# A change to a kernel

A Trainium2 kernel in raw Bass. Each change is traced through the code before it is run; then its result is given, and at the end why.

## The inputs

The reference program's inputs, by name, type and shape:

~~~text
L0_attn_x: float32 [16, 256, 256]
L0_attn_nu_log: float32 [32]
L0_attn_theta_log: float32 [32]
L0_attn_B_re: float32 [32, 256]
L0_attn_B_im: float32 [32, 256]
L0_attn_C_re: float32 [256, 32]
L0_attn_C_im: float32 [256, 32]
L0_attn_D: float32 [256]
L0_ffn_proj1: float32 [1024, 256]
L0_ffn_proj1_bias: float32 [1024]
L0_ffn_proj2: float32 [256, 1024]
L0_ffn_proj2_bias: float32 [256]
L0_ffn_gate_w: float32 [256, 8]
L1_attn_Wq: float32 [256, 3072]
L1_attn_Wkv_a: float32 [256, 128]
L1_attn_kv_norm_w: float32 [64]
L1_attn_Wkv_b: float32 [64, 4096]
L1_attn_Wo: float32 [2048, 256]
L1_ffn_base_w: float32 [256, 256]
L1_ffn_base_b: float32 [256]
L1_ffn_router_w: float32 [8, 256]
L1_ffn_router_b: float32 [8]
L1_ffn_lora_A: float32 [8, 256, 16]
L1_ffn_lora_B: float32 [8, 16, 256]
~~~

## The kernel

This version passes the check below. Parts that the changes do not touch are left out, as marked.

~~~python
from contextlib import ExitStack
import numpy as np
import concourse.bass as bass
from concourse import mybir
F32 = mybir.dt.float32
F32R = mybir.dt.float32r
I32 = mybir.dt.int32
ALU = mybir.AluOpType
ACT = mybir.ActivationFunctionType
AX = mybir.AxisListType
NB = 16
T = 256
D = 256
NH = 16
NT = NB * T // 128
NC = NB // 2
# ... lines 17 to 21 left out
class Program:
# ... lines 23 to 26 left out
        self.count = {}
        self.sems = {}
    def put(self, engine, name, waits, *instructions):
        step = 16 if engine == "D" else 1
        key = f"{name}_{engine}"
        if key not in self.sems:
            self.sems[key] = self.ctx.enter_context(self.nc.semaphore(key))
            self.count[key] = 0
        self.count[key] += step
        self.queue[engine].append((list(waits), instructions, key, step))
        return key, self.count[key]
    def run(self, engine, e):
        seen = {}
        for waits, instructions, key, step in self.queue[engine]:
# ... lines 41 to 47 left out
class Ring:
    def __init__(self, buffers):
        self.buffers = buffers
        self.readers = [[] for _ in buffers]
        self.n = 0
    def take(self):
        i = self.n % len(self.buffers)
        self.n += 1
        assert self.readers[i] is not None, "taken again before its readers were named"
        r, self.readers[i] = self.readers[i], None
        return i, self.buffers[i], r
    def free(self, i, *readers):
        self.readers[i] = list(readers)
class Turns:
    def __init__(self, count, first):
        self.count = count
# ... lines 64 to 70 stand in the diff
          baset, lorab, loraa, routert, out):
    ctx = ExitStack()
    with ctx:
        p = Program(nc, ctx)
        put = p.put
        def sb(name, shape, dt=F32, where=ctx):
            return where.enter_context(nc.sbuf_tensor(name, shape, dt))
        X = sb("X", [128, NT, D])
        CONST = sb("CONST", [128, 128 + 256 + 128 + 2])
# ... lines 80 to 84 left out
        sgn = CONST[:, 512:513]
        sgnc = CONST[:, 513:514]
        VEC = sb("VEC", [128, OFF_END])
        rope_c = sb("rope_c", [128, 2, 2, 32])
        rope_s = sb("rope_s", [128, 2, 2, 32])
# ... lines 90 to 96 left out
        stage = [sb(f"stage{i}", [128, 2048], F32, l0) for i in range(3)]
        stk = sb("stk", [128, 2, 512], F32, l0)
        w1h = sb("w1h", [128, 2, 1024], F32R, l0)
        w1l = sb("w1l", [128, 2, 1024], F32R, l0)
        w2h = sb("w2h", [128, 8, D], F32R, l0)
        w2l = sb("w2l", [128, 8, D], F32R, l0)
        bh = sb("bh", [128, 2, 128], F32R, l0)
        bl = sb("bl", [128, 2, 128], F32R, l0)
        B1 = sb("B1", [128, 8], F32, l0)
        RR = sb("RR", [128, D], F32, l0)
# ... lines 107 to 113 left out
        tsn = sb("tsn", [128, T], F32, l0)
        tci = sb("tci", [128, T], F32, l0)
        tsi = sb("tsi", [128, T], F32, l0)
        g1 = sb("g1", [128, T], F32, l0)
        g2 = sb("g2", [128, T], F32, l0)
        gs = sb("gs", [128, T], F32, l0)
        Z = [sb(f"Z{i}", [128, T], F32, l0) for i in range(2)]
        z0 = sb("z0", [128, 4, D], F32, l0)
        th0 = sb("th0", [128, 2, D], F32, l0)
        par = sb("par", [128, 64], F32, l0)
        pari = sb("pari", [128, 4], I32, l0)
        st0 = sb("st0", [128, 4, 6], F32, l0)
        mv0 = sb("mv0", [128, 4, 2], F32, l0)
        rs0 = sb("rs0", [128, 5, 4], F32, l0)
# ... lines 128 to 133 stand in the diff
        q2b = [sb(f"q2b{i}", [128, 4, 2, 32], F32, l1) for i in range(3)]
        SM = [sb(f"SM{i}", [128, 512], F32, l1) for i in range(3)]
        PP = [sb(f"PP{i}", [128, 512], F32, l1) for i in range(4)]
# ... lines 137 to 163 stand in the diff
            return put("D", name, waits, lambda e: e.dma_start(dst, src))
        d_x = [None] * NC
# ... lines 166 to 180 stand in the diff
            load_x(c)
        def split(waits, src, hi, lo, name):
            a = put("S", name + "h", waits, lambda e: e.activation(hi, src, ACT.Copy))
            b = put("V", name + "l", [*waits, a],
                    lambda e: e.tensor_tensor(lo, src, hi.bitcast(F32), ALU.subtract))
            return a, b
        def drain(steps):
            for _ in steps:
                pass
        def rsqrt(waits, v, eps, name, t, ti):
            half, y, a = t[:, 0, :], t[:, 4, :], t[:, 1, :]
            c = put("V", name, waits, lambda e: e.tensor_scalar(half, v, eps, None, ALU.add))
            c = put("V", name, [c], lambda e: e.tensor_scalar(
                ti, half.bitcast(I32), -0.5, 1597463007.0, ALU.mult, ALU.add))
            src = ti.bitcast(F32)
            yield
            for n in range(4):
                dst = y if n == 3 else t[:, 2 + n % 2, :]
                c = put("V", name, [c], lambda e, s=src: e.tensor_tensor(a, s, s, ALU.mult))
                c = put("V", name, [c], lambda e: e.tensor_tensor(a, a, half, ALU.mult))
                yield
                c = put("V", name, [c], lambda e: e.tensor_scalar(a, a, -0.5, 1.5, ALU.mult, ALU.add))
                c = put("V", name, [c], lambda e, s=src, d=dst: e.tensor_tensor(d, s, a, ALU.mult))
                src = dst
                yield
            return c
        def col(i, n=1):
            return par[:, i:i + n]
        def vp(c, f):
            return put("V", "par", c, f)
        def ts(dst, src, a, b, o1, o2=ALU.bypass):
            return lambda e: e.tensor_scalar(dst, src, a, b, o1, o2)
        def tt(dst, a, b, o):
            return lambda e: e.tensor_tensor(dst, a, b, o)
        MAGIC = 12582912.0
        LN2_HI, LN2_LO = 0.693145751953125, 1.42860682030941723212e-6
        INV_LN2 = 1.4426950408889634
        def exact_exp(c, src, dst, n, base):
            k, r, q, w = (col(base + n * i, n) for i in range(4))
            c = vp([*c], ts(r, src, -87.0, 88.0, ALU.max, ALU.min))
            c = vp([c], ts(k, r, INV_LN2, MAGIC, ALU.mult, ALU.add))
# ... lines 222 to 309 stand in the diff
        k_xn = [None] * NC
        k_xt = [None] * NC
        turned = [None] * NC
        def l0_norm(c):
            q = c % 2
            w = [d_x[c]]
            a = put("V", "bn", w + ([k_xn[c - 1]] if c else []),
                    *[lambda e, i=i: e.bn_stats(st0[:, i, :], X[:, 4 * c + i, :]) for i in range(4)])
            a = put("V", "bn", [a], *[lambda e, i=i: e.bn_aggr(mv0[:, i, :], st0[:, i, :]) for i in range(4)])
            yield
            a = yield from rsqrt([a], mv0[:, :, 1], LN_EPS, "ln0", rs0, ri0[:, :])
            k_xn[c] = put("V", "xn", [a, *xn_r[q]], *[
                lambda e, i=i: e.tensor_scalar(xn[q][:, i, :], X[:, 4 * c + i, :], mv0[:, i, 0:1],
                                               rs0[:, 4, i:i + 1], ALU.subtract, ALU.mult)
                for i in range(4)])
        def l0_turn(c, k):
            q = c % 2
            i, bk, free = tbank.take()
            t = put("T", "tx", [k_xn[c], d_const, *free], *[
                lambda e, j=j: e.transpose(bk[:, 128 * j:128 * j + 128],
                                           xn[q][:, j, 128 * k:128 * k + 128], ident) for j in range(4)])
            h, l = split([t, *xt_r[q]], bk[:, :], xh[q][:, k, :], xl[q][:, k, :], "xt")
            tbank.free(i, h, l)
            k_xt[c] = [h, l]
            turned[c] = [t]
        def three(dst, wh, wl, mh, ml, first, last, skip=False):
# ... lines 336 to 342 left out
        g_prev = []
        def l0_scan(c):
            nonlocal g_prev
            q = c % 2
            i, bk, free = ubank.take()
            m = []
            for k in range(2):
                m += three(bk[:, :], bh[:, k, :], bl[:, k, :], xh[q][:, k, :], xl[q][:, k, :], k == 0, k == 1)
            u = put("T", "bu", [*k_b, *k_xt[c], *free], *m)
            ks = []
# ... lines 353 to 365 stand in the diff
                r = slice(64 * b, 64 * b + 64)
                w = [a, *z_r[b]]
                put("V", "rot", w, lambda e, r=r, b=b: e.tensor_tensor(
                    Z[b][0:64, :], gs[r, :], tc[r, :], ALU.mult))
                zs.append(put("V", "rot", [], lambda e, r=r, b=b: e.tensor_tensor(
                    Z[b][64:128, :], gs[r, :], tsn[r, :], ALU.mult)))
            g_prev = [zs[-1]]
# ... lines 373 to 376 left out
        def l0_y(c, b):
# ... lines 378 to 385 left out
            g = put("G", "dx", [k_xn[c], d_vec, *turned[c]], lambda e: e.tensor_tensor(
                s0[:, 2 * b:2 * b + 2, :], s0[:, 2 * b:2 * b + 2, :], db, ALU.mult))
            v = put("V", "sy", [y, g], lambda e: e.tensor_tensor(
                s0[:, 2 * b:2 * b + 2, :], bk[:, :].rearrange("p (a d) -> p a d", a=2),
                s0[:, 2 * b:2 * b + 2, :], ALU.add))
# ... lines 391 to 397 left out
        def l0_up(c, hb):
            q = c % 2
            i, bk, free = fbank.take()
            m = []
            sl = slice(128 * hb, 128 * hb + 128)
# ... lines 403 to 409 stand in the diff
                hs[v][:, :], bk[:, :], ACT.Gelu, bias=B1[:, hb:hb + 1]))
            fbank.free(i, g)
            a, b = split([g, *h_r[r]], hs[v][:, :], hh[r][:, :], hl[r][:, :], "hs")
            hs_r[v] = [a, b]
            k_h[(c, hb)] = (r, a, b)
            return t
        z_free = []
        def l0_down(c, hb):
            nonlocal z_free
            r, a, b = k_h[(c, hb)]
            m = []
            for t in range(4):
                dst = obank[t // 2][:, 256 * (t % 2):256 * (t % 2) + 256]
                sl = slice(128 * t, 128 * t + 128)
# ... lines 424 to 430 stand in the diff
        def l0_out(c, t):
            nonlocal z_free, th_prev
            z_free = []
            s0 = xn[c % 2]
            for b in range(2):
                sl = slice(2 * b, 2 * b + 2)
                bb = VEC[:, OFF_B2:OFF_B2 + D].unsqueeze(1).broadcast_to([128, 2, D])
                z = put("V", "z0", [t, d_vec, *z_prev[b]], lambda e, b=b, sl=sl: e.tensor_tensor(
                    z0[:, sl, :], obank[b][:, :].rearrange("p (a d) -> p a d", a=2), bb, ALU.add))
                z_free.append(z)
            for b in range(2):
                sl = slice(2 * b, 2 * b + 2)
                xs = slice(4 * c + 2 * b, 4 * c + 2 * b + 2)
                th = put("S", "th0", [z_free[b], *th_prev], lambda e, sl=sl: e.activation(
                    th0[:, :, :], z0[:, sl, :], ACT.Tanh, scale=0.5))
                a = put("V", "x1", [th], lambda e, sl=sl: e.scalar_tensor_tensor(
                    z0[:, sl, :], th0[:, :, :], 1.0, z0[:, sl, :], ALU.add, ALU.mult))
                th_prev = [a]
                a = put("V", "x1", [a, s_tok[b]], lambda e, sl=sl: e.tensor_tensor(
                    s0[:, sl, :], s0[:, sl, :], z0[:, sl, :], ALU.mult))
                a = put("V", "x1", [a], lambda e, sl=sl, xs=xs: e.scalar_tensor_tensor(
                    X[:, xs, :], s0[:, sl, :], 0.5, X[:, xs, :], ALU.mult, ALU.add))
# ... lines 453 to 462 stand in the diff
            a = put("S", "wr", [d_wqr], lambda e: e.activation(
                wq_hi[:, :, :, 64:128], src, ACT.Copy, scale=-SCALE))
            b = put("V", "wr", [a], lambda e: e.scalar_tensor_tensor(
                wq_lo[:, :, :, 64:128], src, -SCALE, wq_hi[:, :, :, 64:128].bitcast(F32),
                ALU.mult, ALU.subtract))
            free2[2] = [a, b]
# ... lines 469 to 484 left out
            b = put("V", "wn", [t, a], lambda e: e.scalar_tensor_tensor(
                lo, src, -SCALE, hi.bitcast(F32), ALU.mult, ALU.subtract))
# ... lines 487 to 524 left out
        def rope_tables():
            toks = []
            for q in range(2):
                for j in range(2):
                    toks.append(put("G", "rt", [d_const], lambda e, q=q, j=j: e.tensor_copy(
                        rope_c[:, q, j, :], cosT[q])))
                    toks.append(put("G", "rt", [], lambda e, q=q, j=j: e.tensor_scalar(
                        rope_s[:, q, j, :], sinT[q], 1.0 if j == 0 else -1.0, 1.0, ALU.mult, ALU.mult)))
            return toks[-1]
        k_rt = rope_tables()
        fill = {
            (1, 1): w_rope,
            (1, 3): lambda: (load_nope(0), load_nope(1), load_m()),
            (2, 4): lambda: w_nope(0, 0), (2, 6): lambda: w_nope(0, 1),
            (3, 1): lambda: w_nope(1, 0), (3, 3): lambda: w_nope(1, 1),
            (3, 4): w_m,
            (3, 5): lambda: (load_o(0), load_o(1)),
# ... lines 542 to 610 stand in the diff
                                       for i in range(2)])
            yield
            a = yield from rsqrt([a], mv1[:, :, 1], LN_EPS, "ln1", rs1, ri1[:, :])
            k = put("V", "yn", [a, *r_yn.readers(b)], *[
                lambda e, i=i: e.tensor_scalar(yn[q][:, i, :], X[:, 2 * b + i, :], mv1[:, i, 0:1],
                                               rs1[:, 4, i:i + 1], ALU.subtract, ALU.mult)
                for i in range(2)])
            r_ln.free(b, k)
            B[b] = {"yn": k, "qt": {}}
        def l1_turn(b):
            q = b % 2
            i, bk, free = tb.take()
            t = put("T", "ty", [B[b]["yn"], *free], *[
                lambda e, k=k, j=j: e.transpose(bk[:, 256 * k + 128 * j:256 * k + 128 * j + 128],
                                                yn[q][:, j, 128 * k:128 * k + 128], ident)
                for k in range(2) for j in range(2)])
            src = bk[:, :].rearrange("p (k n) -> p k n", k=2)
            hi, lo = yh[b % 3][:, :, :], yl[b % 3][:, :, :]
            h = put("S", "yth", [t, *r_yx.readers(b)], lambda e: e.activation(hi, src, ACT.Copy))
            r_yn.free(b, t)
            def low():
                l = put("V", "ytl", [t, h, *r_yx.readers(b)],
                        lambda e: e.tensor_tensor(lo, src, hi.bitcast(F32), ALU.subtract))
                tb.free(i, h, l)
                B[b]["yt"] = [h, l]
            later(low)
        def l1_misc(b, t):
            nonlocal bs_free
            q = b % 2
            sl = slice(128 * t, 128 * t + 128)
# ... lines 641 to 646 left out
            c_ = put("S", "mi", [a, *r_mlt.readers(b)], lambda e: e.activation(
# ... lines 648 to 650 left out
            for k in range(2):
                m += three(bsk[:, 256 * t:256 * t + 256], yh[b % 3][:, k, sl], yl[b % 3][:, k, sl],
                           wm_hi[:, k, 264:520], wm_lo[:, k, 264:520], t == 0 and k == 0, False,
                           skip=True)
            put("T", "ba", bs_free if t == 0 else [], *m)
            B[b][("mi", t)] = c_
        def vk(c, f, name="kv"):
            return put("V", name, c, f)
        def l1_kv(b):
            q = b % 2
# ... lines 661 to 672 stand in the diff
            a = vk([a], lambda e: e.tensor_reduce(lv[:, 0, :], sq[:, :, :], AX.X, ALU.add))
            a = vk([a], lambda e: e.tensor_scalar(lv[:, 1, :], lv[:, 0, :], 1.0 / 64, None, ALU.mult))
            yield
            a = yield from rsqrt([a], lv[:, 1, :], RMS_EPS, "rms", rs2, ri2[:, :])
            kw = VEC[:, OFF_KW:OFF_KW + 64]
            a = put("V", "kvw", [a, *r_kv.readers(b)], *[
                lambda e, t=t: e.scalar_tensor_tensor(KV[b % 4][:, t, 0:64], ML[:, t, 0:64],
                                                      rs2[:, 4, t:t + 1], kw, ALU.mult, ALU.mult)
# ... lines 681 to 692 left out
        def l1_gate(b):
            w = [B[b][("mi", 0)], B[b][("mi", 1)], *r_mlt.readers(b)]
            L, E1, K1, L2, E2, SG, CT_ = (lg[:, i, :, :] for i in range(7))
            n = "gt"
            def bc(v):
                return v.unsqueeze(2).broadcast_to([128, 2, 8])
            def first_of(c, src, top, hot):
                c = vk(c, lambda e: e.tensor_reduce(top, src, AX.X, ALU.max), n)
                c = vk([c], lambda e: e.tensor_tensor(hot, src, bc(top), ALU.is_equal), n)
                yield
                c = vk([c], lambda e: e.tensor_tensor(hot, hot, ramp, ALU.mult), n)
                c = vk([c], lambda e: e.tensor_reduce(lv[:, 4, :], hot, AX.X, ALU.max), n)
                yield
# ... lines 706 to 712 stand in the diff
            c_ = vk([c_], lambda e: e.tensor_tensor(E1, E1, E2, ALU.add), n)
            c_ = vk([c_], lambda e: e.tensor_tensor(L2, L, bc(lv[:, 2, :]), ALU.subtract), n)
            yield
            yield
            c_ = put("S", "gt", [c_], lambda e: e.activation(L2, L2, ACT.Exp))
            for _ in range(6):
                yield
            c_ = vk([c_], lambda e: e.tensor_tensor(E1, E1, L2, ALU.mult), n)
            c_ = vk([c_], lambda e: e.tensor_reduce(lv[:, 5, :], E1, AX.X, ALU.add), n)
            yield
            c_ = vk([c_], lambda e: e.reciprocal(lv[:, 6, :], lv[:, 5, :]), n)
            c_ = vk([c_], lambda e: e.scalar_tensor_tensor(E1, E1, 2.0, bc(lv[:, 6, :]), ALU.mult, ALU.mult), n)
            yield
            c_ = vk([c_], lambda e, t=0: e.tensor_tensor(
# ... lines 727 to 729 left out
            c_ = vk([c_], lambda e: e.tensor_tensor(
# ... lines 731 to 744 left out
        def l1_lora(b):
# ... lines 746 to 753 left out
            z = put("V", "z1", [m, *r_z.readers(b)], lambda e: e.tensor_tensor(
                z1[q][:, :, :], bsk[:, :].rearrange("p (t d) -> p t d", t=2), bb, ALU.add))
            bs_free = [z]
            th = put("S", "th1", [z, *r_w.readers(b)], lambda e: e.activation(
# ... lines 758 to 763 left out
        def l1_q(b, t, g):
            q = b % 2
            sl = slice(128 * t, 128 * t + 128)
# ... lines 767 to 795 left out
        def l1_qt(b, t, g):
            q = b % 2
            n, Q, c1, c3 = B[b][("q", t, g)]
            i, bk, free = tb.take()
            tr = put("T", "tq", [c1, c3, *free], *[
                lambda e, j=j: e.transpose(bk[:, 128 * j:128 * j + 128], Q[:, j, :], ident)
                for j in range(4)])
            qk.free(n, tr)
            e_ = copy(flip(g), "qt", [tr, *r_qt.readers(b)],
                      QT[q][:, t, 4 * g:4 * g + 4, :].rearrange("p h n -> p (h n)"), bk[:, :])
            tb.free(i, e_)
            B[b]["qt"][(t, g)] = e_
        def pair(pi):
            if pi < 2:
# ... lines 810 to 818 stand in the diff
            hd = heads[hf]
            nk = 128 * (qt + 1)
            i, bk, free = sbk.take()
            w = [B[b]["qt"][(qt, h // 4)] for h in hd]
            s = put("T", "s", [B[b]["kt"], *w, *free], *[
                lambda e, j=j, h=h: e.matmul(bk[:, nk * j:nk * j + nk], QT[q][:, qt, h, :],
                                             KT[b % 3][:, 0:nk], start=True, stop=True)
# ... lines 826 to 874 left out
        def l1_pv(b, pi):
# ... lines 876 to 879 left out
            first = pi < 2 or pi % 2 == 0
# ... lines 881 to 895 left out
            if pi < 2 or pi % 2 == 1:
                H = heads[0][0] // 8
                e_ = copy("S" if H else "V", "ot", [m, *r_ot[qt].readers(b)], oT[qt][:, H, :], obk[:, :])
                ob_free = [e_]
# ... lines 900 to 903 left out
        def l1_out(b, qt):
# ... lines 905 to 910 left out
            r_ot[qt].free(b, m)
            a = put("V", "o", [m, B[b]["w"], *r_fo[qt].readers(b)], lambda e: e.tensor_tensor(
                pr[qt][:, :], bk[:, 0:256], w1b[b % 3][:, qt, :], ALU.mult))
            pj.free(i, a)
            f = put("V", "o", [a], lambda e: e.scalar_tensor_tensor(
                fo[qt][:, :], pr[qt][:, :], 0.5, X[:, 2 * b + qt, :], ALU.mult, ALU.add))
            if qt == 1:
                r_w.free(b, f)
            n = 2 * b + qt
# ... lines 920 to 932 stand in the diff
        def start_step():
# ... lines 934 to 961 stand in the diff
            start_step()
            if n < total:
                if m == 0 and nxt < NB:
                    threads.append((l1_gate(nxt), 6))
                if m == 1 and far < NB:
                    threads.append((l1_norm(far), 4))
                if m == 9 and far < NB:
                    threads.append((l1_kv(far), 6))
            for g, per in threads:
# ... lines 971 to 1001 left out
        def _(e):
            p.run("D", e)
            for k in ("out0_D", "out1_D"):
                e.wait_ge(p.sems[k], p.count[k])
        @block.tensor
        def _(e):
            p.run("T", e)
        @block.vector
        def _(e):
            p.run("V", e)
        @block.scalar
        def _(e):
            p.run("S", e)
        @block.gpsimd
        def _(e):
# ... lines 1017 to 1033 left out
def kernel(**inputs):
# ... lines 1035 to 1048 left out
    nuth = np.stack([a["L0_attn_nu_log"], a["L0_attn_theta_log"]], axis=1)
    arrays = {
# ... lines 1051 to 1058 left out
        "nuth": np.tile(nuth, (4, 1)),
# ... lines 1060 to 1073 left out
    for name, v in arrays.items():
        v = np.ascontiguousarray(v)
        feeds[f"in_{name}"] = v
        args.append(nc.dram_tensor(f"in_{name}", v.shape, mybir.dt.from_np(v.dtype),
                                   kind="ExternalInput").ap())
    args.append(nc.dram_tensor("out_0", (128, NT * D), F32, kind="ExternalOutput").ap())
# ... lines 1080 to 1083 left out
~~~

## The check

Each version is built for the chip and then run in the instruction-level simulator with its race detector on. The run must end, and the outputs must be finite and agree with the reference within bounds. A version can fail by a data race, a semaphore race, a deadlock, NaN or inf, wrong values, a read of memory that it has not written, or a refusal by the build. The simulator fills memory that was never written with NaN and refuses most reads of bytes that still belong to an earlier tile.

## Change 1, to the kernel above

~~~diff
--- before.py
+++ after.py
@@ -64,7 +64,7 @@
         self.first = first
         self.named = {}
     def readers(self, n):
-        return self.first if n < self.count else self.named[n - self.count]
+        return self.first(n) if n < self.count else self.named[n - self.count]
     def free(self, n, *readers):
         self.named[n] = list(readers)
 def build(nc, x, consts, vecs, w1t, w2t, b1c, bt, ct, nuth, wqn, wkbt, wqr, wkva, wvbt, wo,
@@ -128,6 +128,30 @@
         ri0 = sb("ri0", [128, 4], I32, l0)
         l0.close()
         l1 = ExitStack()
+        yh = [sb(f"yh{i}", [128, 2, T], F32R, l1) for i in range(2)]
+        yl = [sb(f"yl{i}", [128, 2, T], F32R, l1) for i in range(2)]
+        yn = [sb(f"yn{i}", [128, 2, D], F32, l1) for i in range(2)]
+        ML = sb("ML", [128, 2, 264], F32, l1)
+        MT = sb("MT", [128, 2, 128], F32, l1)
+        KV = [sb(f"KV{i}", [128, 2, 128], F32, l1) for i in range(2)]
+        KT = [sb(f"KT{i}", [128, T], F32, l1) for i in range(2)]
+        kr = sb("kr", [128, 4, 2, 32], F32, l1)
+        sq = sb("sq", [128, 2, 64], F32, l1)
+        lg = sb("lg", [128, 12, 2, 8], F32, l1)
+        lv = sb("lv", [128, 10, 2], F32, l1)
+        st1 = sb("st1", [128, 2, 6], F32, l1)
+        mv1 = sb("mv1", [128, 2, 2], F32, l1)
+        rs1 = sb("rs1", [128, 5, 2], F32, l1)
+        rs2 = sb("rs2", [128, 5, 2], F32, l1)
+        ri1 = sb("ri1", [128, 2], I32, l1)
+        ri2 = sb("ri2", [128, 2], I32, l1)
+        fo = [sb(f"fo{i}", [128, D], F32, l1) for i in range(2)]
+        pr = [sb(f"pr{i}", [128, D], F32, l1) for i in range(2)]
+        z1 = [sb(f"z1{i}", [128, 2, D], F32, l1) for i in range(1)]
+        yh.append(sb("yh2", [128, 2, T], F32R, l1))
+        yl.append(sb("yl2", [128, 2, T], F32R, l1))
+        KV += [sb(f"KV{i}", [128, 2, 128], F32, l1) for i in range(2, 4)]
+        KT.append(sb("KT2", [128, T], F32, l1))
         QT = [sb(f"QT{i}", [128, 2, NH, 128], F32, l1) for i in range(2)]
         QK = [sb(f"QK{i}", [128, 4, 128], F32, l1) for i in range(3)]
         q1b = [sb(f"q1b{i}", [128, 4, 2, 32], F32, l1) for i in range(3)]
@@ -137,27 +161,8 @@
         PT = [sb(f"PT{i}", [128, 512], F32, l1) for i in range(4)]
         st_b = [sb(f"stb{i}", [128, 3, 4], F32, l1) for i in range(4)]
         oT = [sb(f"oT{i}", [128, 2, 512], F32, l1) for i in range(2)]
-        yn = [sb(f"yn{i}", [128, 2, D], F32, l1) for i in range(2)]
-        yh = [sb(f"yh{i}", [128, 2, T], F32R, l1) for i in range(3)]
-        yl = [sb(f"yl{i}", [128, 2, T], F32R, l1) for i in range(3)]
-        KV = [sb(f"KV{i}", [128, 2, 128], F32, l1) for i in range(4)]
-        KT = [sb(f"KT{i}", [128, T], F32, l1) for i in range(3)]
-        ML = sb("ML", [128, 2, 264], F32, l1)
-        MT = sb("MT", [128, 2, 128], F32, l1)
-        kr = sb("kr", [128, 4, 2, 2, 32], F32, l1)
-        sq = sb("sq", [128, 2, 64], F32, l1)
-        lg = sb("lg", [128, 12, 2, 8], F32, l1)
-        lv = sb("lv", [128, 10, 2], F32, l1)
-        st1 = sb("st1", [128, 2, 6], F32, l1)
-        mv1 = sb("mv1", [128, 2, 2], F32, l1)
-        rs1 = sb("rs1", [128, 5, 2], F32, l1)
-        rs2 = sb("rs2", [128, 5, 2], F32, l1)
-        ri1 = sb("ri1", [128, 2], I32, l1)
-        ri2 = sb("ri2", [128, 2], I32, l1)
-        z1 = [sb(f"z1{i}", [128, 2, D], F32, l1) for i in range(2)]
+        z1.append(sb("z11", [128, 2, D], F32, l1))
         w1b = [sb(f"w1b{i}", [128, 2, D], F32, l1) for i in range(3)]
-        fo = [sb(f"fo{i}", [128, D], F32, l1) for i in range(2)]
-        pr = [sb(f"pr{i}", [128, D], F32, l1) for i in range(2)]
         l1.close()
         bank = [ctx.enter_context(nc.psum_tensor(f"bank{i}", [128, 512], F32)) for i in range(8)]
         def load(name, dst, src, waits=()):
@@ -166,15 +171,15 @@
         def load_x(c):
             d_x[c] = load(f"x{c}", X[:, 4 * c:4 * c + 4, :].rearrange("p a b -> p (a b)"),
                           x[:, 4 * c * D:(4 * c + 4) * D])
+        d_nuth = load("nuth", par[:, 0:2], nuth)
         load_x(0)
         d_const = load("const", CONST[:, :], consts)
-        d_nuth = load("nuth", par[:, 0:2], nuth)
         d_w1 = load("w1", stage[0][:, :], w1t)
+        d_b1 = load("b1", B1[:, :], b1c)
+        d_w2 = load("w2", stage[1][:, :], w2t)
         d_bt = load("bt", stk[:, 0, 0:256], bt)
-        d_b1 = load("b1", B1[:, :], b1c)
+        d_ct = load("ct", RR[:, :], ct)
         d_vec = load("vec", VEC[:, :], vecs)
-        d_ct = load("ct", RR[:, :], ct)
-        d_w2 = load("w2", stage[1][:, :], w2t)
         load_x(1)
         d_wqr = load("wqr", stage[2][:, :], wqr)
         for c in range(2, NC):
@@ -222,88 +227,103 @@
             c = vp([c], ts(k, k, MAGIC, None, ALU.subtract))
             c = vp([c], ts(w, k, LN2_HI, None, ALU.mult))
             c = vp([c], tt(r, r, w, ALU.subtract))
+            yield
             c = vp([c], ts(w, k, LN2_LO, None, ALU.mult))
             c = vp([c], tt(r, r, w, ALU.subtract))
+            yield
             c = vp([c], ts(q, r, 1.0 / 5040, 1.0 / 720, ALU.mult, ALU.add))
             for f in (1.0 / 120, 1.0 / 24, 1.0 / 6, 0.5, 1.0, 1.0):
                 c = vp([c], tt(q, q, r, ALU.mult))
                 c = vp([c], ts(q, q, f, None, ALU.add))
+                yield
             c = vp([c], ts(pari[:, 0:n], k, 8388608.0, 1065353216.0, ALU.mult, ALU.add))
             return vp([c], tt(dst, q, pari[:, 0:n].bitcast(F32), ALU.mult))
-        nu, en, theta = col(0), col(2), col(3)
-        c = exact_exp([d_nuth], col(0, 2), col(2, 2), 2, 8)
-        c = vp([c], ts(col(4), en, 1.0, -1.0, ALU.add, ALU.mult))
-        c = exact_exp([c], col(4), col(5), 1, 8)
-        mag = col(5)
-        c = vp([c], ts(col(7), col(4), -87.0, None, ALU.is_gt))
-        c = vp([c], tt(mag, mag, col(7), ALU.mult))
-        c = vp([c], tt(col(6), mag, mag, ALU.mult))
-        c = vp([c], ts(col(6), col(6), -1.0, 1.0, ALU.mult, ALU.add))
-        gt = par[:, 16:21].unsqueeze(2)
-        got = []
-        def keep(steps):
-            got.append((yield from steps))
-        drain(keep(rsqrt([c], col(6), 0.0, "par", gt, pari[:, 0:1])))
-        c = got.pop()
-        c = vp([c], tt(col(6), col(6), par[:, 20:21], ALU.mult))
-        gamma = col(6)
-        c = vp([c], ts(col(24), theta, 0.15915494309189535, MAGIC, ALU.mult, ALU.add))
-        c = vp([c], ts(col(24), col(24), MAGIC, None, ALU.subtract))
-        c = vp([c], ts(col(25), theta, 0.0, None, ALU.add))
-        for part in (6.28125, 0.0019340515136718750, 1.2556659146932927e-06):
-            c = vp([c], ts(col(26), col(24), part, None, ALU.mult))
-            c = vp([c], tt(col(25), col(25), col(26), ALU.subtract))
-        PI = 3.1415925
-        c = vp([c], ts(col(25), col(25), PI, -PI, ALU.min, ALU.max))
-        c = vp([c], ts(col(26), col(25), -1.0, None, ALU.mult))
-        c = vp([c], tt(col(26), col(25), col(26), ALU.max))
-        c = vp([c], ts(col(26), col(26), -1.0, 1.5707963267948966, ALU.mult, ALU.add))
-        c = put("S", "sin", [c], lambda e: e.activation(col(27, 2), col(25, 2), ACT.Sin))
-        ps, pc = col(27), col(28)
-        def unit(c, s, co):
-            c = vp([c], tt(col(30), s, s, ALU.mult))
-            c = vp([c], tt(col(31), co, co, ALU.mult))
-            c = vp([c], tt(col(30), col(30), col(31), ALU.add))
-            c = vp([c], ts(col(30), col(30), -0.5, 1.5, ALU.mult, ALU.add))
-            c = vp([c], tt(s, s, col(30), ALU.mult))
-            return vp([c], tt(co, co, col(30), ALU.mult))
-        c = unit(c, ps, pc)
-        c = vp([c], lambda e: e.memset(tc[:, 0:1], 1.0))
-        c = vp([c], lambda e: e.memset(tsn[:, 0:1], 0.0))
-        n = 1
-        while n < T:
-            def grow(c, n=n, ps=ps, pc=pc):
-                c = vp([c], lambda e: e.tensor_scalar(g1[:, 0:n], tsn[:, 0:n], ps, None, ALU.mult))
-                c = vp([c], lambda e: e.scalar_tensor_tensor(tc[:, n:2 * n], tc[:, 0:n], pc, g1[:, 0:n],
-                                                             ALU.mult, ALU.subtract))
-                c = vp([c], lambda e: e.tensor_scalar(g1[:, 0:n], tc[:, 0:n], ps, None, ALU.mult))
-                return vp([c], lambda e: e.scalar_tensor_tensor(tsn[:, n:2 * n], tsn[:, 0:n], pc,
-                                                                g1[:, 0:n], ALU.mult, ALU.add))
-            c = grow(c)
-            n *= 2
-            if n < T:
-                i = 32 + 2 * (n.bit_length() % 8)
-                ns, nc_ = col(i), col(i + 1)
-                c = vp([c], tt(ns, ps, pc, ALU.mult))
-                c = vp([c], ts(ns, ns, 2.0, None, ALU.mult))
-                c = vp([c], tt(nc_, ps, ps, ALU.mult))
-                c = vp([c], ts(nc_, nc_, -2.0, 1.0, ALU.mult, ALU.add))
-                c = unit(c, ns, nc_)
-                ps, pc = ns, nc_
-        c = vp([c], lambda e: e.tensor_scalar(tci[:, :], tc[:, :], gamma, None, ALU.mult))
-        c = vp([c, d_const], lambda e: e.tensor_scalar(tsi[:, :], tsn[:, :], gamma, sgn, ALU.mult, ALU.mult))
-        c = vp([c, d_ct], lambda e: e.tensor_scalar(RR[:, :], RR[:, :], sgnc, None, ALU.mult))
-        k_tab = c
+        k_tab = []
+        def tables():
+            nu, en, theta = col(0), col(2), col(3)
+            c = yield from exact_exp([d_nuth], col(0, 2), col(2, 2), 2, 8)
+            c = vp([c], ts(col(4), en, 1.0, -1.0, ALU.add, ALU.mult))
+            c = yield from exact_exp([c], col(4), col(5), 1, 8)
+            mag = col(5)
+            c = vp([c], ts(col(7), col(4), -87.0, None, ALU.is_gt))
+            c = vp([c], tt(mag, mag, col(7), ALU.mult))
+            c = vp([c], tt(col(6), mag, mag, ALU.mult))
+            c = vp([c], ts(col(6), col(6), -1.0, 1.0, ALU.mult, ALU.add))
+            gt = par[:, 16:21].unsqueeze(2)
+            c = yield from rsqrt([c], col(6), 0.0, "par", gt, pari[:, 0:1])
+            c = vp([c], tt(col(6), col(6), par[:, 20:21], ALU.mult))
+            gamma = col(6)
+            c = vp([c], ts(col(24), theta, 0.15915494309189535, MAGIC, ALU.mult, ALU.add))
+            c = vp([c], ts(col(24), col(24), MAGIC, None, ALU.subtract))
+            c = vp([c], ts(col(25), theta, 0.0, None, ALU.add))
+            for part in (6.28125, 0.0019340515136718750, 1.2556659146932927e-06):
+                c = vp([c], ts(col(26), col(24), part, None, ALU.mult))
+                c = vp([c], tt(col(25), col(25), col(26), ALU.subtract))
+                yield
+            PI = 3.1415925
+            c = vp([c], ts(col(25), col(25), PI, -PI, ALU.min, ALU.max))
+            c = vp([c], ts(col(26), col(25), -1.0, None, ALU.mult))
+            c = vp([c], tt(col(26), col(25), col(26), ALU.max))
+            c = vp([c], ts(col(26), col(26), -1.0, 1.5707963267948966, ALU.mult, ALU.add))
+            c = put("S", "sin", [c], lambda e: e.activation(col(27, 2), col(25, 2), ACT.Sin))
+            ps, pc = col(27), col(28)
+            def unit(c, s, co):
+                c = vp([c], tt(col(30), s, s, ALU.mult))
+                c = vp([c], tt(col(31), co, co, ALU.mult))
+                c = vp([c], tt(col(30), col(30), col(31), ALU.add))
+                c = vp([c], ts(col(30), col(30), -0.5, 1.5, ALU.mult, ALU.add))
+                c = vp([c], tt(s, s, col(30), ALU.mult))
+                return vp([c], tt(co, co, col(30), ALU.mult))
+            c = unit(c, ps, pc)
+            c = vp([c], lambda e: e.memset(tc[:, 0:1], 1.0))
+            c = vp([c], lambda e: e.memset(tsn[:, 0:1], 0.0))
+            n = 1
+            while n < T:
+                def grow(c, n=n, ps=ps, pc=pc):
+                    c = vp([c], lambda e: e.tensor_scalar(g1[:, 0:n], tsn[:, 0:n], ps, None, ALU.mult))
+                    c = vp([c], lambda e: e.scalar_tensor_tensor(tc[:, n:2 * n], tc[:, 0:n], pc, g1[:, 0:n],
+                                                                 ALU.mult, ALU.subtract))
+                    c = vp([c], lambda e: e.tensor_scalar(g1[:, 0:n], tc[:, 0:n], ps, None, ALU.mult))
+                    return vp([c], lambda e: e.scalar_tensor_tensor(tsn[:, n:2 * n], tsn[:, 0:n], pc,
+                                                                    g1[:, 0:n], ALU.mult, ALU.add))
+                c = grow(c)
+                yield
+                n *= 2
+                if n < T:
+                    i = 32 + 2 * (n.bit_length() % 8)
+                    ns, nc_ = col(i), col(i + 1)
+                    c = vp([c], tt(ns, ps, pc, ALU.mult))
+                    c = vp([c], ts(ns, ns, 2.0, None, ALU.mult))
+                    c = vp([c], tt(nc_, ps, ps, ALU.mult))
+                    c = vp([c], ts(nc_, nc_, -2.0, 1.0, ALU.mult, ALU.add))
+                    c = unit(c, ns, nc_)
+                    yield
+                    ps, pc = ns, nc_
+            c = vp([c], lambda e: e.tensor_scalar(tci[:, :], tc[:, :], gamma, None, ALU.mult))
+            c = vp([c, d_const], lambda e: e.tensor_scalar(tsi[:, :], tsn[:, :], gamma, sgn, ALU.mult, ALU.mult))
+            c = vp([c, d_ct], lambda e: e.tensor_scalar(RR[:, :], RR[:, :], sgnc, None, ALU.mult))
+            k_tab.append(c)
         st3 = stage[0][:, :].rearrange("p (k n) -> p k n", k=2)
-        k_w1 = split([d_w1], st3, w1h[:, :, :], w1l[:, :, :], "w1s")
-        k_b = split([d_bt], stk[:, 0, 0:256].rearrange("p (k n) -> p k n", k=2), bh[:, :, :], bl[:, :, :], "bs")
         st8 = stage[1][:, :].rearrange("p (k n) -> p k n", k=8)
-        k_w2 = split([d_w2], st8, w2h[:, :, :], w2l[:, :, :], "w2s")
+        k_w1, k_w2, k_b = [], [], []
+        free2 = {i: [] for i in range(3)}
+        free_stk = {0: [], 1: []}
+        def weights_1(n):
+            sl = slice(512 * n, 512 * n + 512)
+            k_w1.append(split([d_w1], st3[:, :, sl], w1h[:, :, sl], w1l[:, :, sl], "w1s"))
+            free2[0] = list(k_w1[-1])
+        def weights_2(n):
+            sl = slice(4 * n, 4 * n + 4)
+            k_w2.append(split([d_w2], st8[:, sl, :], w2h[:, sl, :], w2l[:, sl, :], "w2s"))
+            free2[1] = list(k_w2[-1])
+        def weights_b():
+            k_b.extend(split([d_bt], stk[:, 0, 0:256].rearrange("p (k n) -> p k n", k=2),
+                             bh[:, :, :], bl[:, :, :], "bs"))
+            free_stk[0] = list(k_b)
         tbank = Ring([bank[0]])
         fbank = Ring([bank[1], bank[2]])
         obank = [bank[3], bank[4]]
-        ubank = Ring([bank[5]])
-        ybank = Ring([bank[6]])
+        ubank = ybank = Ring([bank[5]])
         wbank = Ring([bank[7]])
         xn_r = [[], []]
         xt_r = [[], []]
@@ -353,13 +373,13 @@
             for b in range(2):
                 r = slice(64 * b, 64 * b + 64)
                 s = slice(256 * b, 256 * b + 256)
-                ks.append(put("V", "rot", [u, k_tab, *g_prev], lambda e, r=r, s=s: e.tensor_tensor(
+                ks.append(put("V", "rot", [u, *k_tab, *g_prev], lambda e, r=r, s=s: e.tensor_tensor(
                     g1[r, :], bk[0:64, s], tci[r, :], ALU.mult)))
                 ks.append(put("V", "rot", [], lambda e, r=r, s=s: e.tensor_tensor(
                     g2[r, :], bk[64:128, s], tsi[r, :], ALU.mult)))
             ubank.free(i, ks[-1])
             a = put("V", "rot", [ks[-1]], lambda e: e.tensor_tensor(g1[:, :], g1[:, :], g2[:, :], ALU.add))
-            a = put("V", "rot", [a], lambda e: e.tensor_tensor_scan(gs[:, :], mag.broadcast_to([128, T]), g1[:, :], 0.0,
+            a = put("V", "rot", [a], lambda e: e.tensor_tensor_scan(gs[:, :], par[:, 5:6].broadcast_to([128, T]), g1[:, :], 0.0,
                                                                     ALU.mult, ALU.add))
             zs = []
             for b in range(2):
@@ -403,7 +423,7 @@
             for k in range(2):
                 m += three(bk[:, :], w1h[:, k, sl], w1l[:, k, sl], xh[q][:, k, :], xl[q][:, k, :],
                            k == 0, k == 1)
-            t = put("T", "f1", [*k_w1, *k_xt[c], *free], *m)
+            t = put("T", "f1", [*k_w1[hb // 4], *k_xt[c], *free], *m)
             r, v = hn[0] % 3, hn[0] % 2
             hn[0] += 1
             g = put("S", "gelu", [t, d_b1, *hs_r[v]], lambda e: e.activation(
@@ -424,7 +444,7 @@
                 first = hb == 0 and t % 2 == 0
                 m += three(dst, hh[r][:, sl], hl[r][:, sl], w2h[:, hb, :], w2l[:, hb, :],
                            first, hb == 7, skip=True)
-            t = put("T", "f2", [a, b, *k_w2, *(z_free if hb == 0 else [])], *m)
+            t = put("T", "f2", [a, b, *k_w2[hb // 4], *(z_free if hb == 0 else [])], *m)
             h_r[r] = [t]
             return t
         x1_k = [None] * NC
@@ -453,10 +473,6 @@
                 z_prev[b] = [a]
             x1_k[c] = a
             xn_r[c % 2] = [a]
-        free2 = {i: [] for i in range(3)}
-        free2[0] = list(k_w1)
-        free2[1] = list(k_w2)
-        free_stk = {0: list(k_b), 1: []}
         k_w = {}
         def w_rope():
             src = stage[2][:, :].rearrange("p (k h n) -> p k h n", k=2, h=NH)
@@ -542,69 +558,36 @@
             (5, 1): lambda: w_o(0, 0), (5, 4): lambda: w_o(0, 1),
             (6, 1): lambda: w_o(1, 0), (6, 4): lambda: w_o(1, 1),
         }
-        drain(l0_norm(0))
-        l0_turn(0, 0)
-        l0_turn(0, 1)
-        l0_scan(0)
-        for c in range(NC):
-            for hb in range(9):
-                if hb < 8:
-                    t = l0_up(c, hb)
-                    if hb == 7:
-                        last_up = t
-                if hb == 0:
-                    norm = l0_norm(c + 1) if c + 1 < NC else iter(())
-                for _ in range(4 if hb < 4 else 0):
-                    next(norm, None)
-                if hb == 1:
-                    l0_y(c, 0)
-                if hb == 3:
-                    l0_y(c, 1)
-                if c + 1 < NC:
-                    if hb == 4:
-                        l0_turn(c + 1, 0)
-                    if hb == 5:
-                        l0_turn(c + 1, 1)
-                    if hb == 7:
-                        l0_scan(c + 1)
-                if hb >= 1:
-                    d = l0_down(c, hb - 1)
-                if (c, hb) in fill:
-                    fill[(c, hb)]()
-            xt_r[c % 2] = [last_up]
-            l0_out(c, d)
-        end0 = [x1_k[NC - 1], ("f2_T", p.count["f2_T"]), ("hsl_V", p.count["hsl_V"]),
-                ("hsh_S", p.count["hsh_S"]), ("th0_S", p.count["th0_S"]), ("dx_G", p.count["dx_G"]),
-                ("y_T", p.count["y_T"]), ("wo_T", p.count["wo_T"]), ("wo_S", p.count["wo_S"]),
-                ("wml_V", p.count["wml_V"]), ("wmh_S", p.count["wmh_S"])]
-        pj = Ring([bank[1], bank[2]])
-        tb = Ring([bank[0], bank[7]])
-        sbk = Ring([bank[5], bank[6]])
-        bsk, obk = bank[3], bank[4]
-        for r_ in (pj, tb, sbk):
-            for i in range(len(r_.buffers)):
-                r_.free(i, *end0)
-        bs_free, ob_free = [*end0], [*end0]
+        end0, endw = [], []
+        tb = pj = wbank
+        sbk = Ring([bank[3], bank[5]])
+        obk, bsk = bank[4], bank[6]
+        bs_free, ob_free = [], end0
         qk = Ring(list(zip(QK, q1b, q2b)))
         sm, pp, pt = Ring(SM), Ring(PP), Ring(PT)
-        for r_ in (qk, sm, pp, pt):
+        st_ring = Ring(st_b)
+        for r_ in (sbk, qk, sm, pp, pt, st_ring):
             for i in range(len(r_.buffers)):
-                r_.free(i, *end0)
+                r_.readers[i] = end0
         B = {}
+        k_ramp = []
+        ramp = lg[:, 11, :, :]
         def flip(n):
             return "S" if n % 2 == 0 else "V"
         def copy(eng, name, waits, dst, src):
             if eng == "S":
                 return put("S", name, waits, lambda e: e.activation(dst, src, ACT.Copy))
             return put("V", name, waits, lambda e: e.tensor_copy(dst, src))
-        r_yn, r_qt, r_z = (Turns(2, end0) for _ in range(3))
-        r_kt, r_yx, r_w = (Turns(3, end0) for _ in range(3))
-        r_kv = Turns(4, end0)
-        r_mlt, r_mt, r_ln = (Turns(1, end0) for _ in range(3))
-        r_ot, r_fo = [Turns(1, end0) for _ in range(2)], [Turns(1, end0) for _ in range(2)]
+        r_qt, r_z = (Turns(2, lambda n: end0) for _ in range(2))
+        r_w = Turns(3, lambda n: end0)
+        r_kt, r_yx = (Turns(3, lambda n: endw if n < 2 else end0) for _ in range(2))
+        r_kv = Turns(4, lambda n: endw if n < 2 else end0)
+        r_yn = Turns(2, lambda n: endw)
+        r_mlt, r_mt, r_ln = (Turns(1, lambda n: endw) for _ in range(3))
+        r_ot, r_fo = ([Turns(1, lambda n: end0) for _ in range(2)] for _ in range(2))
         def l1_norm(b):
             q = b % 2
-            a = put("V", "bn1", [x1_k[b // 2], *end0, *r_ln.readers(b)],
+            a = put("V", "bn1", [x1_k[b // 2], *r_ln.readers(b)],
                     *[lambda e, i=i: e.bn_stats(st1[:, i, :], X[:, 2 * b + i, :]) for i in range(2)])
             yield
             a = put("V", "bn1", [a], *[lambda e, i=i: e.bn_aggr(mv1[:, i, :], st1[:, i, :])
@@ -661,12 +644,12 @@
             w = [B[b][("mi", 0)], B[b][("mi", 1)]]
             r = ML[:, :, 64:128].rearrange("p t (j n) -> p t j n", j=2)
             g = put("G", "kr", [*w, k_rt, *r_mlt.readers(b)], lambda e: e.tensor_tensor(
-                kr[:, 0:2, 0, :, :], r, rope_c[:, :, :, :], ALU.mult))
+                kr[:, 0:2, :, :], r, rope_c[:, :, :, :], ALU.mult))
             g = put("G", "kr", [g], lambda e: e.tensor_tensor(
-                kr[:, 2:4, 0, :, :], r, rope_s[:, :, :, :], ALU.mult))
+                kr[:, 2:4, :, :], r, rope_s[:, :, :, :], ALU.mult))
             gg = put("G", "kr", [g, *r_kv.readers(b)], *[
-                lambda e, j=j: e.tensor_tensor(KV[b % 4][:, :, 64 + 32 * j:96 + 32 * j], kr[:, 0:2, 0, j, :],
-                                               kr[:, 2:4, 0, 1 - j, :], ALU.add) for j in range(2)])
+                lambda e, j=j: e.tensor_tensor(KV[b % 4][:, :, 64 + 32 * j:96 + 32 * j], kr[:, 0:2, j, :],
+                                               kr[:, 2:4, 1 - j, :], ALU.add) for j in range(2)])
             cl = ML[:, :, 0:64]
             a = vk(w, lambda e: e.tensor_tensor(sq[:, :, :], cl, cl, ALU.mult))
             yield
@@ -706,7 +689,7 @@
                 return vk([c], lambda e: e.tensor_tensor(hot, ramp, bc(lv[:, 4, :]), ALU.is_equal), n)
             rb = VEC[:, OFF_RB:OFF_RB + 8].unsqueeze(1).broadcast_to([128, 2, 8])
             c_ = vk(w, lambda e: e.tensor_tensor(L, ML[:, :, 256:264], rb, ALU.add), n)
-            c_ = yield from first_of([c_, k_ramp], L, lv[:, 2, :], E1)
+            c_ = yield from first_of([c_, *k_ramp], L, lv[:, 2, :], E1)
             c_ = vk([c_], lambda e: e.scalar_tensor_tensor(L2, E1, -3e38, L, ALU.mult, ALU.add), n)
             yield
             c_ = yield from first_of([c_], L2, lv[:, 3, :], E2)
@@ -810,9 +793,6 @@
                 return 0, [[8 * pi + i for i in range(4)], [8 * pi + 4 + i for i in range(4)]]
             hgrp, two = (pi - 2) // 2, (pi - 2) % 2
             return 1, [[8 * hgrp + 4 * hf + 2 * two + i for i in range(2)] for hf in range(2)]
-        st_ring = Ring(st_b)
-        for i in range(4):
-            st_ring.free(i, *end0)
         def l1_s(b, pi, hf):
             q = b % 2
             qt, heads = pair(pi)
@@ -920,13 +900,6 @@
             d = put("D", f"out{qt}", [f], lambda e: e.dma_start(out[:, n * D:(n + 1) * D], fo[qt][:, :]))
             r_fo[qt].free(b, d)
             d_out.append(d)
-        def ramp_make():
-            c_ = []
-            for j in range(8):
-                c_.append(put("G", "ra", end0, lambda e, j=j: e.memset(lg[:, 11, :, j:j + 1], 8.0 - j)))
-            return c_[-1]
-        k_ramp = ramp_make()
-        ramp = lg[:, 11, :, :]
         waiting = []
         def later(f):
             waiting.append(f)
@@ -934,28 +907,103 @@
             now, waiting[:] = list(waiting), []
             for f in now:
                 f()
-        def at_once(*fs):
-            for f in fs:
-                f()
-                start_step()
-        drain(l1_norm(0))
-        at_once(lambda: l1_turn(0), lambda: l1_misc(0, 0), lambda: l1_misc(0, 1))
-        drain(l1_norm(1))
-        at_once(lambda: l1_q(0, 0, 0), lambda: l1_turn(1))
-        drain(l1_kv(0))
-        for u in range(1, 8):
-            l1_q(0, u // 4, u % 4)
-            l1_qt(0, (u - 1) // 4, (u - 1) % 4)
-        l1_qt(0, 1, 3)
-        drain(l1_gate(0))
-        at_once(lambda: l1_lora(0), lambda: l1_misc(1, 0), lambda: l1_misc(1, 1))
-        drain(l1_kv(1))
+        make = tables()
+        norm = l0_norm(0)
+        for _ in range(20):
+            next(norm, None)
+            next(make, None)
+        drain(norm)
+        l0_turn(0, 0)
+        l0_turn(0, 1)
+        weights_1(0)
+        threads = []
+        for g in range(8 * NC + 2):
+            c, hb = g // 8, g % 8
+            start_step()
+            for th, per in threads:
+                for _ in range(per):
+                    next(th, None)
+            if g == 1:
+                weights_2(0)
+            if g == 2:
+                weights_1(1)
+            if g == 3:
+                weights_2(1)
+                weights_b()
+            if g < 8 * NC:
+                last_up = l0_up(c, hb)
+                if hb == 0:
+                    norm = l0_norm(c + 1) if c + 1 < NC else iter(())
+                for _ in range(3 if hb < 5 else 0):
+                    next(norm, None)
+                if c == 0 and hb < 4:
+                    for _ in range(9):
+                        next(make, None)
+                if hb == 4:
+                    drain(make)
+                    l0_scan(c)
+                if hb == 6:
+                    l0_y(c, 0)
+                if hb == 7:
+                    l0_y(c, 1)
+                    xt_r[c % 2] = [last_up]
+                if c + 1 < NC:
+                    if hb == 6:
+                        l0_turn(c + 1, 0)
+                    if hb == 7:
+                        l0_turn(c + 1, 1)
+            if g >= 2:
+                d = l0_down((g - 2) // 8, (g - 2) % 8)
+                if (g - 2) % 8 == 7:
+                    l0_out((g - 2) // 8, d)
+            if (c, hb) in fill:
+                fill[(c, hb)]()
+            e = g - 8 * (NC - 1)
+            if e == 0:
+                endw += [("wo_T", p.count["wo_T"]), ("wml_V", p.count["wml_V"]),
+                         ("wmh_S", p.count["wmh_S"])]
+                k_ramp += [put("G", "ra", endw, lambda e, j=j: e.memset(lg[:, 11, :, j:j + 1], 8.0 - j))
+                           for j in range(8)]
+                threads = [(l1_norm(0), 6)]
+            if e == 3:
+                l1_turn(0)
+                threads = [(l1_norm(1), 4)]
+            if e == 5:
+                l1_misc(0, 0)
+            if e == 6:
+                l1_misc(0, 1)
+            if e == 7:
+                threads.append((l1_kv(0), 6))
+            if e == 8:
+                l1_turn(1)
+        end0 += [x1_k[NC - 1], ("f2_T", p.count["f2_T"]), ("hsl_V", p.count["hsl_V"]),
+                 ("hsh_S", p.count["hsh_S"]), ("th0_S", p.count["th0_S"]), ("dx_G", p.count["dx_G"])]
+        for th, per in threads:
+            drain(th)
+        pj, tb = Ring([bank[1], bank[2]]), Ring([bank[0], bank[7]])
+        pj.readers = [end0, end0]
+        tb.readers = [end0, wbank.readers[0]]
+        gate = l1_gate(0)
+        for u in range(9):
+            start_step()
+            if u < 8:
+                l1_q(0, u // 4, u % 4)
+            for _ in range(4):
+                next(gate, None)
+            if u >= 1:
+                l1_qt(0, (u - 1) // 4, (u - 1) % 4)
+            if u == 7:
+                drain(gate)
+        l1_misc(1, 0)
+        l1_lora(0)
+        start_step()
+        l1_misc(1, 1)
+        threads = [(l1_kv(1), 4)]
         Q_AT = {0: 0, 1: 1, 2: 2, 3: 3, 4: 4, 7: 5, 8: 6, 9: 7}
         QT_AT = {1: 0, 2: 1, 3: 2, 4: 3, 5: 4, 8: 5, 9: 6, 10: 7}
         units = [(b, pi, hf) for b in range(NB) for pi in range(6) for hf in range(2)]
         LAG_T, LAG_V, LAG_O = 3, 5, 7
         total = len(units)
-        threads = []
         for n in range(total + LAG_O + 1):
             now, m = n // 12, n % 12
             nxt, far = now + 1, now + 2
~~~

### Trace

1. The hunks in order:
 - `Turns.readers` calls `first(n)`.
 - The l1 buffers are reordered so that those used early come first. `kr` shrinks to [128,4,2,32].
 - DMA loads are reordered.
 - `exact_exp` and the parameter tables become generators, and `k_tab` becomes a list.
 - The weight splits move into `weights_1`, `weights_2` and `weights_b`, the first two halved.
 - `ubank` and `ybank` share bank 5, leaving bank 6 out of layer 0.
 - `l0_scan`, `l0_up` and `l0_down` take the new tokens, and `mag` becomes `par[:, 5:6]`.
 - `free2` and `free_stk` move up.
 - The layer 0 driver moves down, skewed by two groups, with layer 1 work for blocks 0 and 1 in its last chunk.
 - The `end0` waits split into `endw` and `end0`.
 - Rings: `sbk` is banks 3 and 5, `obk` bank 4, `bsk` bank 6. `tb` and `pj` are first `wbank` (bank 7).
 - `k_ramp` becomes a list. The layer 1 prologue is reordered.

2. SBUF overlay: which layer 0 bytes lie under the early l1 buffers? Assuming both stacks begin at one address (lines 90 to 96 are left out), `stage` is 3*8192 = 24576 bytes and `stk` 4096, so `w1h` begins at 28672. Early l1:
 - `yh`+`yl` 8192, `yn` 4096 (12288), `ML` 2112 (14400), `MT` 1024 (15424).
 - `KV`, `KT` 4096 (19520), `kr` 1024, `sq` 512, `lg` 768 (21824).
 - Small vectors 240 (22064), `fo`+`pr` 4096 (26160), `z1[0]` 2048 (28208).

 Padding the small ones to 32 bytes adds under 200, still below 28672. `yh2`, `yl2`, `KV2`, `KV3` and `KT2` reach `w1h`, and their Turns give `end0` for n >= 2. The split of waits matches the overlay.

3. Does `endw` cover the staging readers? It holds `wo_T`, `wml_V`, `wmh_S`, taken at g = 56; the last printed fill is (6, 4), g = 52. Earlier readers on S and V sit ahead of those tokens in strict FIFO queues. `wo_S` is dropped, but `l1_turn(0)` takes `wbank`; the free of that bank after `w_o` is left out.

4. Tables: `exact_exp` now yields and is called with `yield from`. `drain(make)` at g = 4 precedes `l0_scan(0)`, so `*k_tab` holds its token when expanded. Scratch `par`/`pari` is separate from `rs0`/`ri0`, so interleaving with `l0_norm(0)` shares no bytes.

5. Weight halves: `l0_up(0,0)` at g = 0 reads `k_w1[0]`, appended before the loop; hb = 4 at g = 4 reads `k_w1[1]`, appended at g = 2. `l0_down(0,0)` at g = 2 reads `k_w2[0]` from g = 1, and hb = 4 at g = 6 reads `k_w2[1]` from g = 3. `k_b` is filled at g = 3, before the scan at g = 4. Each index exists in time.

6. Layer 0 double buffers: `l0_turn(c+1)` at hb 6 and 7 waits `xt_r[(c+1)%2]`, the last `f1` of chunk c-1. The scan's `bu` for c-1 was queued at hb 4, ahead of that `f1`; the Trainium skill on TensorE says matmuls complete in program order. That token covers both readers.

7. Are generators far enough along? `l1_norm` needs 12 resumes (two yields, nine in `rsqrt`). Block 0 gets 6 at e = 1 and 6 at e = 2, before `l1_turn(0)` at e = 3. Block 1 gets 4 at e = 4, 5 and 6, before e = 8. `low` of `l1_turn(0)` runs at e = 4, before `l1_misc(0,0)` takes `wbank` at e = 5; `low` of `l1_turn(1)` runs at e = 9, before `tb` is rebound. The bank use at the end of `l1_kv` is left out.

8. `end0` is one list shared by reference and filled by `end0 +=` before `l1_q(0,0,0)`; rings and Turns that hold it expand it later. Banks 1 to 5 get it at their first layer 1 use. `bs_free` starts as `[]`, while bank 6 has no layer 0 user now, so block 0's first write needs no wait.

9. Prologue order and bank 6. The old order was `l1_lora(0)`, `l1_misc(1, 0)`, `l1_misc(1, 1)`. The new order is `l1_misc(1, 0)`, `l1_lora(0)`, `start_step()`, `l1_misc(1, 1)`. `bsk` is a single bank. `l1_misc` issues `put("T", "ba", bs_free if t == 0 else [], *m)`, writing `bsk[:, 256 * t:256 * t + 256]`. `l1_lora` reads all of `bsk[:, :]` in `z1` and only then sets `bs_free = [z]`. Does something protect block 0's sums until `z1` has read them?
 - Block 0: `l1_misc(0,0)` at e = 5 and `l1_misc(0,1)` at e = 6 fill both halves.
 - `l1_misc(1,0)`: `bs_free` is still `[]`, since no `l1_lora` has been queued. Its first product has `t == 0 and k == 0` true, the start argument, so it overwrites columns 0:256 of block 0. By the Trainium skill on PSUM, a first matmul clears the written bits of the whole 2 KiB bank.
 - `l1_lora(0)` then reads block 1's base in columns 0:256 as block 0's. Nothing restores block 0's values, so `z1` is wrong on every schedule.

10. The last call in that group: `l1_misc(1,1)` passes `[]` for `ba`, and writes columns 256:512 of bank 6. `z1` on V reads the same columns after waiting for `m`. Does another wait order `ba` behind `z1`? The bank taken for its `mi` product comes from `pj`, two banks, whose last readers belong to work queued before `z1` (an `l1_q` copy, or `l1_misc(1,0)` if `l1_lora` takes a bank). Lines 641 to 646 are left out; the printed tokens give no wait on `z`. Under the old order `l1_misc(1,0)` waited `bs_free = [z]`, which covered both halves through T's queue. That cover is gone: T writes bank 6 while V may be reading it. The PSUM page calls for a semaphore here, since a TensorE write and a VectorE read of one bank and quadrant collide.

11. Remaining places: the `kr` slices lose one index consistently in all uses. `k_ramp` memsets wait `endw` and are expanded in `l1_gate`. `r_mlt` for block 1 is asked after the gate is drained; its free is not printed.

12. Weighing: the moved `l1_misc(1, 0)` makes block 0's lora base wrong with certainty, and it also removes the only wait between `z1` on V and `ba` of `l1_misc(1,1)` on T in bank 6. The unordered pair is met during the run by the race detector, before any comparison of outputs. The forecast is a data race on bank 6, with wrong values behind it.

Verdict before the run: it fails with a data race (chance of passing: 4 in 100).

### Result

The version failed with a data race.

~~~text
PsumBankConflict: PSUM bank conflict (core 0): DVE READ(bank6) and the earlier PE WRITE(bank6) both use PSUM bank 6, partitions 0-31, and nothing orders them: the earlier instruction is PE instruction #1486 and engine DVE is only synchronized with PE instructions through #1474.
Prior Instruction I-2003 :  PE Matmult out=[dt.float32@bank6_set+256:[[512, 128], [1, 256]]] in=[dt.float32r@wm_hi_set+784:[[1040, 128], [1, 256]], dt.float32r@yh1_set+384:[[512, 128], [1, 128]]] start_tensor_calc=False stop_tensor_calc=False tile_size=(128, 128) tile_position=(0, 0)  update:S[ba_T]++1
Current Instruction I-8540 : DVE TensorTensor wait:S[lo_T]>=1 out=[dt.float32@z10_set:[[512, 128], [1, 512]]] in=[dt.float32@bank6_set:[[512, 128], [1, 512]], dt.float32@VEC_set+512:[[840, 128], [0, 2], [1, 256]]] op=AluOpType.add  update:S[z1_V]++1
~~~

## Trying a fix

Steps 9 and 10 found it. PE #1486 is `ba` of `l1_misc(1, 1)`: bank6 +256, `yh1` +384. I-8540 is `z1` of `l1_lora(0)`. Block 1's sums must wait for `bs_free = [z]`, so `l1_lora(0)` has to be queued before both `l1_misc(1, t)` calls.

~~~diff
--- before.py
+++ after.py
@@ -995,6 +995,7 @@
             if u == 7:
                 drain(gate)
+        l1_lora(0)
+        start_step()
         l1_misc(1, 0)
-        l1_lora(0)
         start_step()
         l1_misc(1, 1)
~~~

`l1_misc(1, 0)` now expands `bs_free` as `[z]`, and T's queue holds `l1_misc(1, 1)` behind that wait, so neither matmul group starts before `z1` has read bank 6. The two `start_step()` calls repeat the old spacing of deferred work. The gate is already drained, so the order adds no circular wait. What remains is a later fault that the stop hid, such as `l1_kv(1)` now overlapping `l1_gate(1)`, whose ends are left out; a pass is likely. Chance of passing: 79 in 100.

The patched version passed the check.

The run confirms the order: with `l1_lora(0)` queued first, the check passes; no chip ran the patched version. The patch cures the fault and keeps the rest of the change. It gives up issuing block 1's first product ahead of `l1_lora(0)`. The need of the `start_step()` that the patch adds, between `l1_lora(0)` and `l1_misc(1, 0)`, is not proven. The forecast's worry about `l1_kv(1)` and `l1_gate(1)` rested on left-out lines; no fault showed there.

## Why change 1 failed

The deciding rule is on the Trainium skill's PSUM page: a TensorE write and a VectorE read of one bank and quadrant need a semaphore between them. Before the change, `bs_free = [z]` gave that wait to the `t == 0` write, and the T queue carried it to `t == 1`. A chip would be harmed: such an overlap raises `PSUM_COLLISION`, and the lost sums need no overlap.

The trace in hindsight. The verdict was right. Step 10 decided it, and step 9 named the cause that both bank 6 faults share. Step 10's argument about the `mi` bank rested on left-out lines; the result settles that no other wait ordered the pair. Step 9's overwritten sums follow from `l1_misc(1, 0)` being queued ahead of `l1_lora(0)`, but the failing run stopped before any comparison of outputs; the patched version lacks that fault. Steps 2 and 3 rested partly on left-out allocations and fills; the patched version keeps those lines, and the check accepted them.

To carry over. When calls that write one buffer, such as a PSUM bank, are reordered, check that the call which records the buffer's reader still comes before the next call that takes its wait, unless another wait orders the two. Check also which later writes, issued with no wait, relied on that one through queue order.
